# A change to a kernel

A Trainium2 kernel in raw Bass. Each change is traced through the code before it is run; then its result is given, and at the end why.

## The inputs

From the reference program:

~~~python
kernel_name = 'mk_gnn_ffn_d1_gnn_r8_9b7e7c'
~~~

The reference program's inputs, by name, type and shape:

~~~text
x: float32 [1250, 768]
src: int32 [21250]
dst: int32 [21250]
L0_gnn_W1: float32 [1024, 768]
L0_gnn_att_src1: float32 [8, 128]
L0_gnn_att_dst1: float32 [8, 128]
L0_gnn_b1: float32 [1024]
L0_gnn_W2: float32 [768, 1024]
L0_gnn_att_src2: float32 [1, 768]
L0_gnn_att_dst2: float32 [1, 768]
L0_gnn_b2: float32 [768]
L0_ffn_fc1_w: float32 [384, 768]
L0_ffn_fc1_b: float32 [384]
L0_ffn_fc2_w: float32 [768, 384]
L0_ffn_fc2_b: float32 [768]
L0_ffn_gate_pair: float32 [6, 2, 768]
L0_ffn_atom_in_w: float32 [5, 384, 768]
L0_ffn_atom_in_b: float32 [5, 384]
L0_ffn_atom_out_w: float32 [5, 768, 384]
L0_ffn_atom_out_b: float32 [5, 768]
L0_ffn_balance_bias: float32 [6, 2]
~~~

## The kernel

This version passes the check below. Parts that the changes do not touch are left out, as marked.

~~~python
from contextlib import ExitStack
import concourse.bass as bass
from concourse import mybir
F32 = mybir.dt.float32
F32R = mybir.dt.float32r
F16 = mybir.dt.float16
I32 = mybir.dt.int32
ACT = mybir.ActivationFunctionType
ALU = mybir.AluOpType
RMAX = bass.bass_isa.ReduceOp.max
N, D = 1250, 768
H, C = 8, 128
HC = H * C
FH = 384
NE = 21250
NP = 125
NT = N // NP
NG = NT // 2
GW = 2 * NP
# ... lines 20 to 23 left out
NW = NT * SUB
# ... lines 25 to 30 left out
KD, KC, KF = D // 128, HC // 128, FH // 128
# ... lines 32 to 37 left out
SLOPE = 0.2
EPS = 1e-16
LN_EPS = 1e-5
# ... lines 41 to 46 stand in the diff
ROWT = FUSED - 1
ROWN = ROWT * NP
WH = HC + 2 * H
THIRDS = ((6, 0, 352), (7, 352, 704), (5, 704, WH))
HALVES = ((6, 0, 512), (7, 512, HC))
LOGIT0 = HC - 704
TURNED = 256
CUT = 112
ROWS = ((0, CUT), (CUT, NP))
TWO = 16 * len(ROWS)
# ... lines 57 to 62 left out
def ds(start, size):
    return bass.ds(start, size)
def alone(engine):
    engine.nop(nofuse=True)
# ... lines 67 to 69 left out
def at(hh, k, lag):
    kk = k - lag
    return (kk // NG) % 2, kk % NG, 2 * NG * hh + kk, 2 * hh + kk // NG
# ... lines 73 to 82 left out
def turned_bank(first, step, b):
    return (FIRST_TBANK if first and step == 0 else TBANK)[b]
def down_bank(i, j):
    return 2 if (i, j) == (NG - 1, 1) else 6
def gnn_ffn_kernel(nc, x, src_cols, dst_cols, dst_rows, W1, W1T, as1T, ad1T, b1c, W2, W2T, as2T, ad2T,
                   b2, fc1T, fc1b, fc2T, fc2b, gate_pair, atom_inT, atom_inb, atom_outT, atom_outb,
                   balance, out):
# ... lines 90 to 95 stand in the diff
        def sb(name, shape, dt=F32, where=ctx):
            return where.enter_context(nc.sbuf_tensor(name, shape, dt))
        def sem(name):
            return ctx.enter_context(nc.semaphore(name))
        ident = sb("ident", [128, 128])
        zeros16 = sb("zeros16", [NP, 128], F16)
        att1 = sb("att1", [C, 2, H])
        att2 = sb("att2", [128, 2, KD])
        attz = sb("attz", [C, H, 2 * H])
# ... lines 105 to 108 left out
        b1_sb = sb("b1_sb", [C, H])
        fc1b_sb = sb("fc1b_sb", [128, KF])
        tiny = sb("tiny", [NP, 1])
        powers = sb("powers", [NP, 4])
        as1c = sb("as1c", [NP, 2])
# ... lines 114 to 119 stand in the diff
        w_ctx.close()
        w_ctx = ExitStack()
        atom_w = [sb(f"atom_w{i}", [128, KD * FH], F32, w_ctx) for i in range(2)]
        tok_ctx = ExitStack()
        gp = sb("gp", [NCLS, 2, D], F32, tok_ctx)
        tok_ctx.close()
        tok_ctx = ExitStack()
        bo = sb("bo", [NCLS, 2, D], F32, tok_ctx)
        tok_ctx.close()
        tok_ctx = ExitStack()
        cw = sb("cw", [NCLS, 2, D], F32, tok_ctx)
        tok_ctx.close()
        w_ctx.close()
        w_ctx = ExitStack()
# ... lines 134 to 183 left out
        LC = sb("LC", [NP, NT, N])
# ... lines 185 to 206 left out
        whole = ExitStack()
        xT = [sb(f"xT{p}", [128, KD, NP], F32, whole) for p in range(2)]
        whole.close()
        xT_lo = [sb(f"xT_lo{p}", [128, KD, NP], F32R, p1) for p in range(2)]
        xT_first = sb("xT_first", [128, KD, NP], F32, p1)
        h1st = [sb(f"h1st{p}", [NP, HC], F32, p1) for p in range(2)]
# ... lines 213 to 215 left out
        p1.close()
        p3 = ExitStack()
        asb = [sb("asb0", [128, 2, N], F32, p3), None]
# ... lines 219 to 225 stand in the diff
        rden = [sb(f"rden{q}", [NP, NT], F32, p3) for q in range(2)]
        h1s = [sb(f"h1s{q}", [NP, NT, C], F32, p3) for q in range(2)]
        rrow = sb("rrow", [NT, H, NP + 3], F32, p3)
# ... lines 229 to 235 stand in the diff
        p4 = ExitStack()
        w2_ctx = ExitStack()
        w2_hi = sb("w2_hi", [128, KC, D + 2], F32R, w2_ctx)
        w2_ctx.close()
        x2 = [sb(f"x2_{j}", [NP, D], F32, p4) for j in range(2)]
        fc1_sb = sb("fc1_sb", [128, KD, FH], F32, p4)
        whole = ExitStack()
        fc2_sb = sb("fc2_sb", [128, KF, D], F32, whole)
        whole.close()
        fc2_lo = sb("fc2_lo", [128, KF, D], F32R, p4)
        pad5 = sb("pad5", [128, 16], F32, p4)
        hi_ctx = ExitStack()
        h1Tt_hi = [sb(f"h1Tt_hi{p}", [C, H, NP], F32R, hi_ctx) for p in range(2)]
# ... lines 249 to 254 left out
        L5 = [sb(f"L5_{j}", [NP, N], F32, p4) for j in range(2)]
        LCt = sb("LCt", [NP, N], F32, p4)
        as2 = sb("as2", [NP, N], F32, p4)
        h2_lo = sb("h2_lo", [NP, NT, D], F32R, p4)
        as2c = [sb(f"as2c{p}", [NP, 1], F32, p4) for p in range(2)]
        mx5 = sb("mx5", [NP, 2], F32, p4)
        nm5 = sb("nm5", [NP, 2], F32, p4)
        den5 = sb("den5", [NP, 2], F32, p4)
        dn5 = sb("dn5", [NP, 2], F32, p4)
        rden5 = sb("rden5", [NP, 2], F32, p4)
# ... lines 265 to 285 left out
        bank = [ctx.enter_context(nc.psum_tensor(f"bank{b}", [128, 512], F32)) for b in range(8)]
# ... lines 287 to 297 left out
        logit_full, logit_rows, column_full, logit_done, h1_full, h1_out = (
            sem(n) for n in ("logit_full", "logit_rows", "column_full", "logit_done", "h1_full", "h1_out"))
# ... lines 300 to 312 left out
        head_first = sem("head_first")
        head_in = [sem(f"head_in{q}") for q in range(2)]
        asb_in = [sem(f"asb_in{q}") for q in range(2)]
        nadh_done, stt_done, max_done, nm_ready = (sem(n) for n in ("nadh_done", "stt_done", "max_done", "nm_ready"))
        exp_done, tb_full, tb_evac, agg_done = (sem(n) for n in ("exp_done", "tb_full", "tb_evac", "agg_done"))
        dn_done, rden_ready, rden_turned, rden_rows = (
            sem(n) for n in ("dn_done", "rden_ready", "rden_turned", "rden_rows"))
        agg_out, rden_stored, scaled, relu_done = (sem(n) for n in ("agg_out", "rden_stored", "scaled", "relu_done"))
        rd_first, rd_in = sem("rd_first"), [sem(f"rd_in{p}") for p in range(2)]
# ... lines 322 to 330 stand in the diff
        x2f_done = [sem(f"x2f_done{j}") for j in range(2)]
        hid_full, gelu_done, ffn_full = sem("hid_full"), sem("gelu_done"), sem("ffn_full")
# ... lines 333 to 339 left out
        pick_zero, pick_done, gate_step, cls_done, cls_stored = (
            sem(n) for n in ("pick_zero", "pick_done", "gate_step", "cls_done", "cls_stored"))
# ... lines 342 to 347 stand in the diff
        def _(sp):
            def load_x(t):
                for a, b in ROWS:
                    sp.dma_start(xin[t % 2][a:b, :], x[t * NP + a:t * NP + b, :]).then_inc(x_in[t % 2], 16)
            def store_lc(t):
                sp.wait_ge(lc_done, t + 1)
                flat = lc_d.rearrange("n m -> (n m)")[t * NP * N:(t + 1) * NP * N]
                for a, b in ROWS:
                    sp.dma_start(flat.rearrange("(w p r) -> p w r", w=SUB, p=NP)[a:b, :, :],
                                 LCw[t % 2][a:b, :].rearrange("p (w r) -> p w r", w=SUB)).then_inc(lc_stored[t % 2], 16)
            def load_lc(t):
                sp.wait_ge(lc_stored[t % 2], TWO * (t // 2 + 1))
                for a, b in ROWS:
                    sp.dma_start(LC[a:b, t, :], lc_d[t * NP + a:t * NP + b, :]).then_inc(lc_in[t // 2], 16)
# ... lines 362 to 384 left out
                load_lc(i - 1)
            def load_features(q, h):
# ... lines 387 to 392 stand in the diff
                             ).then_inc(asb_in[q], 16)
            sp.wait_ge(rows_stored, 16)
# ... lines 395 to 399 left out
            for p in range(2):
                sp.wait_ge(h1_stored[p], TWO * (NG - 1))
            sp.wait_ge(xn_ready, NT)
            for a, b in ROWS:
                sp.dma_start(h1s[0][a:b, 0:8, :], h1_d[0:FIRST, 0:C].rearrange("(s p) c -> p s c", p=NP)[a:b, :, :]
                             ).then_inc(head_first, 16)
            sp.wait_ge(h1_stored[0], TWO * NG)
            for a, b in ROWS:
                sp.dma_start(h1s[0][a:b, 8, :], h1_d[FIRST:FIRST + NP, 0:C][a:b, :]).then_inc(head_first, 16)
            store_lc(9)
            load_lc(8)
            for p in range(2):
                sp.wait_ge(h1_stored[p], TWO * NG)
            load_lc(9)
# ... lines 414 to 419 stand in the diff
                load_w2n(k)
            def store_reciprocals(m, h, rows, t0, t1):
                sp.wait_ge(rden_rows, m + 1)
                sp.dma_start(rden_d[ds(h, 1), t0 * NP:t1 * NP].rearrange("a (t n) -> (a t) n", t=t1 - t0),
                             rows.rearrange("t a n -> t (a n)")).then_inc(rden_stored, 16)
            def store_even(hh):
                store_reciprocals(3 * hh, 2 * hh, rrow[:, ds(2 * hh, 1), 0:NP], 0, NT)
            def store_odd_first(hh):
                store_reciprocals(3 * hh + 1, 2 * hh + 1, rrow[0:LATE, ds(2 * hh + 1, 1), 0:NP], 0, LATE)
            def store_odd_last(hh):
                store_reciprocals(3 * hh + 2, 2 * hh + 1, rlast[:, ds(hh, 1), 0:NP], LATE, NT)
            with sp.Fori(0, H // 2 - 1) as hh:
                for q in range(2):
                    if q == 1:
                        store_odd_first(hh)
                    sp.wait_ge(stt_done, NT * (2 * hh + q) + NT)
                    load_logits(q, 2 * hh + q + 2)
                    (store_even, store_odd_last)[q](hh)
                    sp.wait_ge(agg_done, NG * (2 * hh + q) + NG)
# ... lines 439 to 441 left out
            def load_reciprocals(t):
# ... lines 443 to 445 left out
                sp.dma_start(to[:, :, :], rden_d.rearrange("(a h) n -> a h n", a=1)[:, :, t * NP:(t + 1) * NP]
                             .to_broadcast([C, H, NP])).then_inc(rd_first if t < 2 else rd_in[t % 2], 16)
# ... lines 448 to 453 left out
            sp.wait_ge(max_done, NT * H)
# ... lines 455 to 457 left out
            sp.wait_ge(agg_out, NG * H)
            for p in range(2):
# ... lines 460 to 466 stand in the diff
                first = NCLS if i == j == 0 else 0
                t = 2 * i + j
# ... lines 469 to 521 left out
            for a, b in ROWS:
                sp.dma_start(out[N - GW + a:N - GW + b, :], x2f[0][a:b, :]).then_inc(out_stored[0], 16)
# ... lines 524 to 528 left out
            sp.wait_ge(out_stored[0], TWO * NG)
            sp.wait_ge(out_stored[1], TWO * (NG + 1))
            sp.wait_ge(cls_stored, 16)
        @block.gpsimd
        def _(pool):
# ... lines 534 to 552 left out
            def scale_by_sums(t):
                p = t % 2
                pool.wait_ge(sq_ready, t)
                pool.tensor_scalar(var[p][:, :], mv[p][:, 1:2], 1.0 / D, LN_EPS, ALU.mult, ALU.add).then_inc(rstd_ready, 1)
                pool.wait_ge(rstd_ready, 2 * t)
                pool.tensor_tensor(rstd[:, t:t + 1], var[p][:, :], powers[:, 0:1], ALU.pow).then_inc(rstd_ready, 1)
                if t not in CENTRED:
                    pool.wait_ge(rstd_ready, 2 * t + 1)
                    pool.wait_ge(xn_ready, 1)
                    pool.tensor_scalar(nmr[p][:, :], stats[p][:, 0, 0:1], rstd[:, t:t + 1], None, ALU.mult
                                       ).then_inc(nmr_ready, 1)
# ... lines 564 to 571 stand in the diff
            pool.wait_ge(logit_rows, 2 * (NT - FUSED))
            pool.wait_ge(rows_stored, 16)
            pool.dma_start(row_d[:, :, ROWN:N], rows1[:, :, ROWN:N]).then_inc(rows_stored, 16)
            def load_x5(n):
                for a, b in ROWS:
                    pool.dma_start(x5[a:b, :], x[n * NP + a:n * NP + b, :]).then_inc(x5_in, 16)
            def add_bias(n):
                pool.wait_ge(x5_in, TWO * (n + 1))
                pool.tensor_tensor(x5[:, :], x5[:, :], b2_sb[0:NP, :], ALU.add).then_inc(xb_done, 1)
            def start_out(n):
                i, j = n // 2, n % 2
                if i > 0:
                    pool.wait_ge(out_stored[j], TWO * i)
                pool.tensor_tensor(x2f[j][:, :], x2[j][:, :], fc2b_sb[0:NP, :], ALU.add).then_inc(x2f_done[j], 1)
# ... lines 586 to 597 left out
            pool.wait_ge(agg_done, NG * H)
            pool.wait_ge(agg_out, NG * H)
# ... lines 600 to 611 left out
        def _(act):
# ... lines 613 to 616 left out
            act.wait_ge(edges_in, 3 * TWO)
# ... lines 618 to 620 left out
            act.dma_start(w1n_sb[:, :, :], W1.rearrange("(h c) d -> c h d", c=C)).then_inc(w1n_in, 16)
            def normalise(t):
# ... lines 623 to 625 left out
                act.activation(xn[p][:, :], xin[p][:, :], ACT.Identity, bias=nmr[p][:, 0:1],
                               scale=rstd[:, t:t + 1]).then_inc(xn_ready, 1)
# ... lines 628 to 642 left out
            def log_counts(t):
                act.wait_ge(cnt_full, t + 1)
                freed(act, lc_stored[t % 2], TWO * (t // 2))
                for b in range(3):
                    c0, c1 = b * 2 * GW, min((b + 1) * 2 * GW, SUB * GW)
                    last = act.activation(LCw[t % 2][:, c0:c1], bank[b][0:NP, 0:c1 - c0], ACT.Ln,
                                          bias=tiny[:, 0:1], scale=2.0)
                last.then_inc(ln_done, 1)
            def features_out(t):
# ... lines 652 to 654 left out
                scale = 1.0
                if t in CENTRED:
                    act.wait_ge(rstd_ready, 2 * t + 1)
                    scale = rstd[:, t:t + 1]
                if t == NT - 1:
                    act.activation(h1s[0][:, t, :], bank[pieces[0][0]][0:NP, 0:C], ACT.Copy, scale=1.0
                                   ).then_inc(head_in[0], TWO)
# ... lines 662 to 670 left out
                c.then_inc(h1_out, 1)
            def centre_first():
                act.wait_ge(stat_step, 3)
                act.activation(xn[0][:, :], xin[0][:, :], ACT.Identity, bias=nmr[0][:, 0:1], scale=1.0).then_inc(xn_ready, 1)
            def means(t):
                p = t % 2
                act.wait_ge(x_in[p], TWO * (t // 2 + 1))
                act.wait_ge(stat_step, 4)
                freed(act, xt_full, t - 1)
                act.activation(xn[p][:, :], xin[p][:, :], ACT.Identity, bias=0.0, scale=1.0,
                               accum_out=mv[p][:, 0:1]).then_inc(mean_step, 1)
                act.wait_ge(mean_step, 2 * t - 1)
                act.activation(stats[p][:, 0, 0:1], mv[p][:, 0:1], ACT.Copy, scale=-1.0 / D).then_inc(mean_step, 1)
                act.wait_ge(mean_step, 2 * t)
            def centre(t):
# ... lines 686 to 690 left out
                act.activation(xin[p][:, :], xn[p][:, :], ACT.Square, accum_out=mv[p][:, 1:2]).then_inc(sq_ready, 1)
            def squares(t):
                p = t % 2
                freed(act, rstd_ready, 2 * t - 4)
                act.activation(xn[p][:, :], xin[p][:, :], ACT.Square, bias=stats[p][:, 0, 0:1], scale=1.0,
                               accum_out=mv[p][:, 1:2]).then_inc(sq_ready, 1)
            def store_h1(t):
                act.wait_ge(h1_out, t + 1)
                for a, b in ROWS:
                    act.dma_start(h1_d[t * NP + a:t * NP + b, :], h1st[t % 2][a:b, :]).then_inc(h1_stored[t % 2], 16)
# ... lines 701 to 706 left out
            for k in range(KD):
                act.wait_ge(w1_in[k // 2], 16)
                act.copy(w1_hi[:, k, 0:HC], w1_sb[:, k, 0:HC]).then_inc(w1_hi_done, 1)
# ... lines 710 to 718 left out
            rows_turned(2)
            means(3)
# ... lines 721 to 726 stand in the diff
                if i + 1 < NT:
# ... lines 728 to 733 stand in the diff
                    if i + 4 < NT:
                        load_x(i + 4)
                elif i + 2 < NT:
# ... lines 737 to 742 left out
                    log_counts({2: 2, 3: 3, 5: 6, 6: 7}[i])
            def exp(hh, k, first=False, last=False):
# ... lines 745 to 754 stand in the diff
                lag = 1
                if (first and k < lag) or (last and k - lag >= 2 * NG):
                    return
                q, g, n, h = at(hh, k, lag)
                for b in range(5):
# ... lines 760 to 768 stand in the diff
                    return
                m, h, q, t0, t1 = b
                act.wait_ge(rden_turned, m + 1)
                to = rlast[:, ds(hh if k else hh + -1, 1), 0:NP] if (t0, t1) == (LATE, NT) else None
                if to is None:
                    to = rrow[t0:t1, ds(h, 1), 0:NP]
                act.copy(to.rearrange("t a n -> t (a n)"), bank[4][0:t1 - t0, 0:NP]).then_inc(rden_rows, 1)
            def sums_out(hh, k, first=False, last=False):
                lag = 3
                if (first and k < lag) or (last and k - lag >= 2 * NG):
                    return
                q, g, n, h = at(hh, k, lag)
                if first and k == lag:
                    for p in range(2):
                        act.wait_ge(h1_stored[p], TWO * NG)
                    act.wait_ge(rows_stored, 32)
                act.wait_ge(agg_done, n + 1)
                act.copy(hT[:, ds(h, 1), g * GW:(g + 1) * GW].rearrange("c h n -> c (h n)"),
                         bank[2 + (k - lag) % 2][:, 0:GW]).then_inc(agg_out, 1)
            def step(hh, k, **at_end):
                evac(hh, k, **at_end)
                exp(hh, k, **at_end)
                rows_out_of(hh, k, **at_end)
                sums_out(hh, k, **at_end)
# ... lines 793 to 804 left out
            act.wait_ge(stt_done, NT * H)
            def w2_higher(ks):
                for k in ks:
                    act.copy(w2_hi[:, k, :], w2_sb[:, k, :]).then_inc(hi_done, 1)
# ... lines 809 to 814 left out
            def tile_of_hT(p, i):
# ... lines 816 to 818 left out
                act.copy(h1Tt_hi[p][:, :, :], hT[:, :, ds((2 * i + p) * NP, NP)]).then_inc(tile_ready, 1)
# ... lines 820 to 832 left out
            act.wait_ge(max_done, NT * H)
            for p in range(2):
                act.wait_ge(lc_stored[p], TWO * NG)
            act.wait_ge(agg_out, NG * H)
            act.wait_ge(agg_done, NG * H)
# ... lines 838 to 842 left out
            def slope_5(n):
# ... lines 844 to 847 left out
                    act.wait_ge(h2b_done, n + 1)
                act.activation(L5[j][:, :], as2[:, :], ACT.Identity, bias=nad2[:, n:n + 1], scale=SLOPE
# ... lines 850 to 856 stand in the diff
                for b in range(5):
                    act.wait_ge(t5_full, 5 * i + b + 1)
                    if b == 0 and not first:
                        act.wait_ge(agg_done, NG * H + 2 * i)
                    act.copy(PT5_hi[:, 2 * b:2 * b + 2, :],
                             bank[T5BANK[i][b]][0:NP, 0:2 * GW].rearrange("p (s n) -> p s n", s=2)).then_inc(t5_high, 1)
            def ffn_5(i, tokens=False):
                for c in range(3):
                    act.wait_ge(y_full, 3 * i + c + 1)
                    act.copy(yT[:, 2 * c:2 * c + 2, :, :], bank[YBANK[c]][:, 0:2 * GW]
                             .rearrange("p (k j n) -> p k j n", k=2, j=2)).then_inc(y_evac, 1)
                if tokens:
                    act.wait_ge(y_evac, 3)
                    act.copy(tokT[:, :, :], yT[:, :, 0, 0:TOK]).then_inc(tokT_done, 1)
                def gelu(to, m):
                    return act.activation(to[:, m, :], bank[6 + m // 2][:, (m % 2) * GW:(m % 2 + 1) * GW], ACT.Gelu,
                                          bias=fc1b_sb[:, m:m + 1], scale=1.0)
# ... lines 874 to 881 left out
            def split_fc2():
                act.wait_ge(ffn_in, 32)
                for m in range(KF):
                    act.copy(fc2_hi[:, m, :], fc2_sb[:, m, :]).then_inc(hi_done, 1)
            def units_out(part):
                for c in range(0, len(UNITS[part]), 4):
                    rows, at0 = TOK * min(4, len(UNITS[part]) - c), c // 4 * PIECE
                    last = act.copy(pre[0:rows, at0:at0 + PIECE], bank[7][0:rows, UNIT0 + at0:UNIT0 + at0 + PIECE])
                last.then_inc(pre_done, 1)
            def hidden_of_atoms(part):
                act.wait_ge(units_turned, part + 1)
                for c, u in enumerate(UNITS[part]):
                    at0 = TOK * (c % 4)
                    g = act.activation(hid[:, u, :], bank[c // 4][:, at0:at0 + NCLS], ACT.Gelu,
                                       bias=atom_b[:, u:u + 1], scale=1.0)
# ... lines 897 to 926 left out
            act.activation(lg[2][:, :], lg[1][:, :], ACT.Exp).then_inc(gate_exp, 1)
# ... lines 928 to 941 left out
        def _(pe):
# ... lines 943 to 995 left out
            def logit_products(t):
                j = t - FUSED
                pe.wait_ge(xT_ready, t + 1)
                if j == 0:
                    pe.wait_ge(h1_out, FUSED)
# ... lines 1001 to 1010 left out
            def logit_turn(t):
                if t == 0:
                    pe.wait_ge(col_done, 1)
                else:
                    pe.wait_ge(h1_out, t + 1)
# ... lines 1016 to 1018 left out
            def spread_last(j):
                pe.wait_ge(as1c_out, j + 1)
                pe.wait_ge(xT_ready, NT)
                if j == 0:
                    pe.wait_ge(h1_out, FUSED)
# ... lines 1024 to 1028 left out
            def products(t, parts=(0, 1, 2), pieces=None, count=None):
# ... lines 1030 to 1034 left out
                for part, (rows, weights) in enumerate(((xT_hi, w1_hi), (xT_hi, w1_lo), (xT_lo, w1_hi))):
# ... lines 1036 to 1039 left out
                    for b, c0, c1 in pieces or (THIRDS if t < FUSED else HALVES):
# ... lines 1041 to 1044 left out
                        elif part == 0:
                            pe.wait_ge(h1_out, t)
# ... lines 1047 to 1092 left out
            pe.wait_ge(h1_out, 1)
# ... lines 1094 to 1125 left out
            def turn_bank(hh, k, b, first=False, last=False):
                lag = 1
                if (first and k < lag) or (last and k - lag >= 2 * NG):
                    return
                q, g, n, h = at(hh, k, lag)
                if b == 0:
                    pe.wait_ge(exp_done, n + 1)
                if first and k == lag and b == 3:
                    pe.wait_ge(row1_out, 1)
                if first and k == lag + 1 and b == 2:
# ... lines 1136 to 1141 stand in the diff
                    if k in (6, 8):
                        pe.wait_ge(watt_done, (4, 6)[k // 8])
                for s in range(2):
                    for j in range(2):
                        mm = pe.transpose(bank[turned_bank(first, k - lag, b)][0:NP, (2 * s + j) * NP:(2 * s + j + 1) * NP],
# ... lines 1147 to 1172 stand in the diff
                    return
                m, h, q, t0, t1 = b
                pe.wait_ge(rden_ready, m + 1)
                if not (first and k == NG):
                    pe.wait_ge(rden_rows, m)
                pe.transpose(bank[4][0:t1 - t0, 0:NP], rden[q][:, t0:t1], ident[0:NP, 0:NP]).then_inc(rden_turned, 1)
            def step(hh, k, **at_end):
# ... lines 1180 to 1187 stand in the diff
                    pe.wait_ge(w2n_in, 16 * KD)
                    pe.wait_ge(att_in, 16 * 2)
                    pe.wait_ge(tb_evac, NG * (k - 1))
# ... lines 1191 to 1195 left out
                if k == 8:
                    pe.wait_ge(tb_evac, NG * (k - 1))
# ... lines 1198 to 1210 left out
            pe.wait_ge(tb_evac, NG * NG * H)
# ... lines 1212 to 1232 left out
            pe.wait_ge(agg_out, NG * H)
# ... lines 1234 to 1310 left out
            def half_5(i, j, b):
# ... lines 1312 to 1317 left out
                if b == 1:
                    mm.then_inc(agg_done, 1)
# ... lines 1320 to 1425 left out
        def _(dve):
# ... lines 1427 to 1466 left out
            dve.tensor_scalar(qa[:, :], srcf[:, :], 1.0 / GW, 0.5 / GW - 0.5, ALU.mult, ALU.add).then_inc(edge_step, 1)
            dve.wait_ge(edge_step, 2)
            dve.tensor_scalar(qb[:, :], qa[:, :], 1.5 * 2.0 ** 23, None, ALU.add).then_inc(edge_step, 1)
            dve.wait_ge(edge_step, 3)
            dve.tensor_scalar(qc[:, :], qb[:, :], -1.5 * 2.0 ** 23, None, ALU.add).then_inc(edge_step, 1)
# ... lines 1472 to 1481 left out
            first, last = bank[2][0:1, 128:128 + NW], bank[2][0:1, 128 + NW:128 + 2 * NW]
# ... lines 1483 to 1509 left out
            def local_rows(t):
                dve.tensor_scalar(g16[t % 2][:, :], gcol[:, :], -float(t * SUB * NP), None, ALU.add).then_inc(g16_set, 1)
# ... lines 1512 to 1537 left out
            def mend(t):
                dve.wait_ge(ln_done, t + 1)
                v = LCw[t % 2][:, :]
                dve.scalar_tensor_tensor(v, v, 1e30, v, ALU.mult, ALU.min).then_inc(lc_done, 1)
            def first_column_out():
# ... lines 1543 to 1545 left out
                dve.tensor_scalar(nad1[:, :, 0], bank[5][0:NP, LOGIT0 + H:LOGIT0 + 2 * H], rstd[:, 0:1], SLOPE - 1.0,
                                  ALU.mult, ALU.mult).then_inc(col_done, 1)
            def column_scaled(t):
                dve.wait_ge(h1_out, t + 1)
                dve.tensor_scalar(nad1[:, :, t], cols[t % 2][:, H:2 * H], SLOPE - 1.0, None, ALU.mult).then_inc(col_done, 1)
            def rows_of(t):
                dve.wait_ge(rows_full, t + 1)
                turned = bank[4][0:H, TURNED:TURNED + NP]
                dve.tensor_copy(rows1[:, 0, t * NP:(t + 1) * NP], turned)
                dve.tensor_scalar(rows1[:, 1, t * NP:(t + 1) * NP], turned, SLOPE, None, ALU.mult).then_inc(rows_out, 1)
# ... lines 1556 to 1609 left out
            for k in range(KD):
# ... lines 1611 to 1615 left out
                dve.tensor_tensor(w1_lo[:, k, 0:HC], w1_sb[:, k, 0:HC], w1_hi[:, k, 0:HC].bitcast(F32),
                                  ALU.subtract).then_inc(w1_lo_done, 1)
# ... lines 1618 to 1623 left out
            turned = bank[5][:, 256:256 + 2 * H * KD].rearrange("p (k c) -> p k c", k=KD)
            dve.tensor_copy(watt1[:, :, :], turned)
            dve.tensor_copy(w1_hi[:, :, HC:WH], turned).then_inc(watt_done, 1)
# ... lines 1627 to 1672 left out
            def reciprocals(hh, k, first=False, last=False):
# ... lines 1674 to 1678 left out
                dve.tensor_scalar(dn[q][:, t0:t1], den[q][:, t0:t1], EPS, None, ALU.add).then_inc(dn_done, 1)
                dve.wait_ge(dn_done, m + 1)
                dve.reciprocal(rden[q][:, t0:t1], dn[q][:, t0:t1]).then_inc(rden_ready, 1)
            def logits(hh, k, first=False, last=False):
# ... lines 1683 to 1693 left out
                for j in range(2):
# ... lines 1695 to 1697 left out
                    elif k == 1:
                        dve.wait_ge(lc_stored[0], TWO * NG)
                    dve.scalar_tensor_tensor(L[r][:, :], asb[q][0:NP, 1, :], nadh[q][:, t:t + 1], asb[q][0:NP, 0, :],
                                             ALU.add, ALU.max).then_inc(stt_done, 1)
                reciprocals(hh, k, first=first)
                for j in range(2):
                    r, t = (2 * k + j) % 4, 2 * g + j
                    dve.wait_ge(stt_done, 2 * n + (j + 1))
# ... lines 1706 to 1719 stand in the diff
                    watt2_out()
            for k in range(2 * NG):
                step(0, k, first=True)
# ... lines 1723 to 1725 left out
            with dve.Fori(1, H // 2) as hh:
                for k in range(2 * NG):
                    step(hh, k)
            def w2_lower(ks):
                for k in ks:
                    dve.wait_ge(hi_done, k + 1)
                    dve.tensor_tensor(w2_lo[:, k, :], w2_sb[:, k, :], w2_hi[:, k, :].bitcast(F32), ALU.subtract
                                      ).then_inc(lo_done, 1)
            def scale(p, i):
# ... lines 1735 to 1738 left out
                dve.wait_ge(agg_out, NG * (H - 1) + 1 + i)
                part = hT[:, :, ds((2 * i + p) * NP, NP)]
                by = rdA if isinstance(i, int) and i == 0 else rdT
                dve.tensor_tensor(part, part, by[p][:, :, :], ALU.mult).then_inc(scaled, 1)
            def finish(p):
                dve.wait_ge(scaled, p + 1)
                for h in range(H):
# ... lines 1746 to 1751 stand in the diff
                scale(p, 0)
                finish(p)
            w2_lower(range(0, KC))
            for p in range(2):
                dve.wait_ge(lc_stored[p], TWO * NG)
            def h2_out(p, i):
                t = 2 * i + p
                dve.wait_ge(h2a_done, t + 1)
                last = bank[2 * p + 1]
                dve.tensor_copy(as2c[p][:, :], last[0:NP, HALF:HALF + 1])
                dve.tensor_scalar(nad2[:, ds(t, 1)], last[0:NP, HALF + 1:HALF + 2], SLOPE - 1.0, None, ALU.mult)
# ... lines 1763 to 1767 left out
            def row_of(source, count, start, width):
                dve.wait_ge(row_full, count)
                dve.tensor_copy(as2[:, ds(start, width)], source[0:NP, 0:width]).then_inc(row_out, 1)
            def tile_row(p, i):
                row_of(bank[4 + p], 2 * i + (p + 1), (2 * i + p) * NP, NP)
            def tile_lower(p, i):
                dve.wait_ge(tile_ready, 2 * i + (p + 1))
                dve.tensor_tensor(h1Tt_lo[p][:, :, :], hT[:, :, ds((2 * i + p) * NP, NP)],
                                  h1Tt_hi[p][:, :, :].bitcast(F32), ALU.subtract).then_inc(tile_lo_done, 1)
# ... lines 1777 to 1785 left out
            with dve.Fori(1, NG - 1) as i:
# ... lines 1787 to 1790 left out
                scale(1, i + 1)
# ... lines 1792 to 1794 left out
            row_of(bank[6], NT - 2, N - GW, GW)
            row_of(bank[5], NT - 1, N - GW - NP, NP)
            def lower_5(i):
                for b in range(5):
                    dve.wait_ge(t5_high, 5 * i + b + 1)
                    dve.tensor_tensor(PT5_lo[:, 2 * b:2 * b + 2, :],
                                      bank[T5BANK[i][b]][0:NP, 0:2 * GW].rearrange("p (s n) -> p s n", s=2),
# ... lines 1802 to 1827 stand in the diff
                    c = slice(b * HALF, (b + 1) * HALF)
                    s = dve.scalar_tensor_tensor(x2[j][:, c], bank[2 + 2 * j + b][0:NP, 0:HALF], rden5[:, j:j + 1],
                                                 x5[:, c], ALU.mult, ALU.add)
# ... lines 1831 to 1839 left out
                dve.tensor_scalar(var5[j][:, :], mv5[j][:, 1:2], LN_EPS, None, ALU.add).then_inc(ln_step, 1)
# ... lines 1841 to 1843 left out
                dve.tensor_scalar(y5[j][:, :], x2[j][:, :], mv5[j][:, 0:1], rstd5[j][:, 0:1],
                                  ALU.subtract, ALU.mult).then_inc(y_ready, 1)
# ... lines 1846 to 2015 left out
~~~

## The check

Each version is built for the chip and then run in the instruction-level simulator with its race detector on. The run must end, and the outputs must be finite and agree with the reference within bounds. A version can fail by a data race, a semaphore race, a deadlock, NaN or inf, wrong values, a read of memory that it has not written, or a refusal by the build. The simulator fills memory that was never written with NaN and refuses most reads of bytes that still belong to an earlier tile.

## Change 1, to the kernel above

~~~diff
--- before.py
+++ after.py
@@ -41,6 +41,9 @@
 NORM_EPS = 1e-12
 FLOOR = -1e29
 LATE = 6
+BATCHES = 3 * H // 2
+PART = 2
+HL = HC - C
 FIRST = 8 * NP
 FUSED = NT - 2
 CENTRED = range(0, FUSED)
@@ -90,6 +93,7 @@
     h1_d = nc.dram_tensor("h1_scratch", (N, HC), F32).ap()
     row_d = nc.dram_tensor("src_logit_rows", (H, 2, N), F32).ap()
     lc_d = nc.dram_tensor("log_count_scratch", (N, N), F32).ap()
+    parts_d = nc.dram_tensor("parts_scratch", (2, NP, HL), F32).ap()
     rden_d = nc.dram_tensor("reciprocal_scratch", (H, N), F32).ap()
     ctx = ExitStack()
     with ctx:
@@ -114,6 +118,9 @@
         plan = sb("plan", [1, 2 * NT], I32)
         w_ctx = ExitStack()
         w1n_sb = sb("w1n_sb", [C, H, D], F32, w_ctx)
+        w_ctx.close()
+        w_ctx = ExitStack()
+        parted = sb("parted", [NP, 2, HL], F32R, w_ctx)
         w_ctx.close()
         w_ctx = ExitStack()
         w2n_sb = sb("w2n_sb", [128, KD, HC], F32, w_ctx)
@@ -219,7 +226,7 @@
         L = [sb(f"L{r}", [NP, N], F32, p3) for r in range(4)]
         asb[1] = sb("asb1", [128, 2, N], F32, p3)
         nadh = [sb(f"nadh{q}", [NP, NT], F32, p3) for q in range(2)]
-        mx = [sb(f"mx{q}", [NP, NT], F32, p3) for q in range(2)]
+        pad_mx = sb("pad_mx", [NP, 2 * 16], F32, p3)
         nm = [sb(f"nm{q}", [NP, NT], F32, p3) for q in range(2)]
         den = [sb(f"den{q}", [NP, NT], F32, p3) for q in range(2)]
         dn = [sb(f"dn{q}", [NP, NT], F32, p3) for q in range(2)]
@@ -229,7 +236,10 @@
         rlast = sb("rlast", [NT - LATE, H // 2, NP + 3], F32, p3)
         wrow2 = sb("wrow2", [2, HC], F32, p3)
         rdA = [sb(f"rdA{p}", [C, H, NP], F32, p3) for p in range(2)]
-        pad3 = sb("pad3", [128, 4064 - 2 * H * NP - 512], F32, p3)
+        h1p = [sb(f"h1p{q}", [NP, 2, C], F32R, p3) for q in range(2)]
+        PT_hi = [sb(f"PT_hi{p}", [NP, GW], F32R, p3) for p in range(2)]
+        PT_lo = [sb(f"PT_lo{p}", [NP, GW], F32R, p3) for p in range(2)]
+        pad3 = sb("pad3", [128, 4064 - 2 * H * NP - 512 - 1512 - 16], F32, p3)
         PT = [sb(f"PT{s}", [NP, NT, GW], F32, p3) for s in range(2)]
         hT = sb("hT", [C, H, N], F32, p3)
         p3.close()
@@ -322,9 +332,8 @@
         tile_ready, h2_full, h2a_done, h2b_done = (sem(n) for n in ("tile_ready", "h2_full", "h2a_done", "h2b_done"))
         row_full, row_out = sem("row_full"), sem("row_out")
         lct_in, bo_in, t5_high = sem("lct_in"), sem("bo_in"), sem("t5_high")
-        slope5, stt5, max5 = sem("slope5"), sem("stt5"), sem("max5")
+        slope5 = sem("slope5")
         t5_full, t5_evac, y_full, y_evac = sem("t5_full"), sem("t5_evac"), sem("y_full"), sem("y_evac")
-        dn5_done, rden5_done = sem("dn5_done"), sem("rden5_done")
         x5_in, xb_done = sem("x5_in"), sem("xb_done")
         x2_done = [sem(f"x2_done{j}") for j in range(2)]
         ln_step, y_ready = sem("ln_step"), sem("y_ready")
@@ -342,6 +351,8 @@
         gate_exp, gate_root = sem("gate_exp"), sem("gate_root")
         hi_done, lo_done, tile_lo_done = sem("hi_done"), sem("lo_done"), sem("tile_lo_done")
         w1_hi_done, w1_lo_done, xT_lo_done = sem("w1_hi_done"), sem("w1_lo_done"), sem("xT_lo_done")
+        parted_done, parts_stored = sem("parted_done"), sem("parts_stored")
+        part_high, lower_done = sem("part_high"), sem("lower_done")
         powers_set, rstd5_ready = sem("powers_set"), sem("rstd5_ready")
         block = ctx.enter_context(nc.Block())
         @block.sync
@@ -387,6 +398,9 @@
                 for a, b in ROWS:
                     sp.dma_start(h1s[q][a:b, :, :], h1_d[:, ds(h * C, C)].rearrange("(s p) c -> p s c", p=NP)[a:b, :, :]
                                  ).then_inc(head_in[q], 16)
+                    sp.dma_start(h1p[q][a:b, :, :].bitcast(F32),
+                                 parts_d[:, :, ds(h * C + -C, C)].rearrange("l p c -> p l c")[a:b, :, :]
+                                 ).then_inc(head_in[q], 16)
             def load_logits(q, h):
                 row = row_d[ds(h, 1), :, :].rearrange("a b n -> a (b n)")
                 sp.dma_start(asb[q][:, :, :].rearrange("p b n -> p (b n)"), row.to_broadcast([128, 2 * N])
@@ -414,6 +428,7 @@
             sp.wait_ge(rows_stored, 32)
             sp.wait_ge(xt_full, NT)
             load_logits(1, 1)
+            sp.wait_ge(parts_stored, TWO)
             load_features(1, 1)
             sp.wait_ge(wattp, 1)
             for k in range(KD):
@@ -460,7 +475,7 @@
                 sp.wait_ge(lc_stored[p], TWO * NG)
             def lc_load(n):
                 if n > 0:
-                    sp.wait_ge(max5, n)
+                    sp.wait_ge(max_done, NT * H + n)
                 for a, b in ROWS:
                     sp.dma_start(LCt[a:b, :], lc_d[n * NP + a:n * NP + b, :]).then_inc(lct_in, 16)
             def out_store(i, j):
@@ -564,8 +579,17 @@
             pool.wait_ge(powers_set, 2)
             pool.wait_ge(stat_step, 4)
             pool.tensor_tensor(rstd[:, 0:1], var[0][:, :], powers[:, 0:1], ALU.pow).then_inc(rstd_ready, 1)
+            def part_features():
+                pool.tensor_tensor(parted[:, 1, :], h1st[PART % 2][:, C:HC], parted[:, 0, :].bitcast(F32), ALU.subtract
+                                   ).then_inc(parted_done, 1)
+                pool.wait_ge(parted_done, 1)
+                for a, b in ROWS:
+                    pool.dma_start(parts_d.rearrange("l p c -> p l c")[a:b, :, :], parted[a:b, :, :].bitcast(F32)
+                                   ).then_inc(parts_stored, 16)
             for t in range(1, NT):
                 scale_by_sums(t)
+                if t == PART + 3:
+                    part_features()
             pool.wait_ge(rows_out, ROWT)
             pool.dma_start(row_d[:, :, 0:ROWN], rows1[:, :, 0:ROWN]).then_inc(rows_stored, 16)
             pool.wait_ge(rows_out, FUSED)
@@ -721,6 +745,8 @@
             centre(3)
             load_x(5)
             for i in range(2, NT):
+                if i - 1 == PART + 2:
+                    act.wait_ge(parted_done, 1)
                 features_out(i - 1)
                 if i in (2, 5):
                     log_counts({2: 1, 5: 5}[i])
@@ -728,6 +754,9 @@
                     rows_turned(i + 1)
                 if i in (4, 7, 8):
                     log_counts({4: 4, 7: 8, 8: 9}[i])
+                if i - 1 == PART:
+                    act.wait_ge(h1_out, PART + 1)
+                    act.copy(parted[:, 0, :], h1st[PART % 2][:, C:HC])
                 if i + 2 in CENTRED:
                     means(i + 2)
                     centre(i + 2)
@@ -745,10 +774,10 @@
                 if last:
                     return
                 q, g, n, h = at(hh, k, 0)
-                act.wait_ge(nm_ready, n + 1)
                 for j in range(2):
                     r, t = (2 * k + j) % 4, 2 * g + j
-                    e = act.activation(L[r][:, :], L[r][:, :], ACT.Exp, bias=nm[q][:, t:t + 1], scale=1.0,
+                    act.wait_ge(max_done, 2 * n + (j + 1))
+                    e = act.activation(L[r][:, :], L[r][:, :], ACT.Exp, bias=nm[q][:, t:t + 1], scale=-1.0,
                                        accum_out=den[q][:, t:t + 1])
                 e.then_inc(exp_done, 1)
             def evac(hh, k, first=False, last=False):
@@ -760,9 +789,13 @@
                     act.wait_ge(tb_full, NG * n + b + 1)
                     if b == 0 and not (first and k - lag < 2):
                         act.wait_ge(agg_done, n + -1)
-                    act.copy(PT[(k - lag) % 2][:, 2 * b:2 * b + 2, :],
-                             bank[turned_bank(first, k - lag, b)][0:NP, 0:2 * GW].rearrange("p (s n) -> p s n", s=2)
-                             ).then_inc(tb_evac, 1)
+                    turned = bank[turned_bank(first, k - lag, b)]
+                    if b == PART // 2 and not (first and k - lag < NG):
+                        act.copy(PT_hi[(k - lag) % 2][:, :], turned[0:NP, 0:GW]).then_inc(part_high, 1)
+                        act.copy(PT[(k - lag) % 2][:, PART + 1, :], turned[0:NP, GW:2 * GW]).then_inc(tb_evac, 1)
+                    else:
+                        act.copy(PT[(k - lag) % 2][:, 2 * b:2 * b + 2, :],
+                                 turned[0:NP, 0:2 * GW].rearrange("p (s n) -> p s n", s=2)).then_inc(tb_evac, 1)
             def rows_out_of(hh, k, first=False, last=False):
                 b = batch(hh, k, first)
                 if b is None:
@@ -850,7 +883,7 @@
                                ).then_inc(slope5, 1)
             def exp_5(n):
                 j = n % 2
-                act.wait_ge(nm_ready, NG * H + n + 1)
+                act.wait_ge(nm_ready, n + 1)
                 act.activation(L5[j][:, :], L5[j][:, :], ACT.Exp, bias=nm5[:, j:j + 1], scale=1.0,
                                accum_out=den5[:, j:j + 1]).then_inc(exp_done, 1)
             def evac_5(i, first=False):
@@ -1136,6 +1169,8 @@
                     pe.wait_ge(h1_out, NT)
                 if b == 0 and not (first and k == lag):
                     pe.wait_ge(tb_evac, NG * n)
+                if b == PART // 2 and not (first and k - lag <= NG):
+                    pe.wait_ge(lower_done, n + -NG)
                 if first and b == 4:
                     if k == lag:
                         pe.wait_ge(logit_done, NT - FUSED)
@@ -1147,26 +1182,32 @@
                                           L[(2 * (k - lag) + j) % 4][:, (2 * b + s) * NP:(2 * b + s + 1) * NP],
                                           ident[0:NP, 0:NP])
                 mm.then_inc(tb_full, 1)
-            def aggregate(hh, k, b, first=False, last=False):
+            def aggregate(hh, k, first=False, last=False):
                 lag = 2
                 if (first and k < lag) or (last and k - lag >= 2 * NG):
                     return
                 q, g, n, h = at(hh, k, lag)
-                if b == 0:
-                    pe.wait_ge(tb_evac, NG * n + NG)
-                    if first and k == lag:
-                        pe.wait_ge(head_first, 2 * TWO)
-                    elif g == 0:
+                p = (k - lag) % 2
+                pe.wait_ge(tb_evac, NG * n + NG)
+                if first and k == lag:
+                    pe.wait_ge(head_first, 2 * TWO)
+                elif g == 0:
+                    pe.wait_ge(head_in[q], 2 * TWO * (hh + q) + TWO * (1 - q))
+                if not (first and k - lag < 2):
+                    pe.wait_ge(agg_out, n + -1)
+                sums = bank[2 + p][:, 0:GW]
+                plain = first and k - lag < NG
+                for s in range(NT):
+                    if first and k == lag and s == 8:
                         pe.wait_ge(head_in[q], TWO * (hh + 1))
-                    if not (first and k - lag < 2):
-                        pe.wait_ge(agg_out, n + -1)
-                if first and k == lag and b == 4:
-                    pe.wait_ge(head_in[q], TWO * (hh + 1))
-                for s in range(2 * b, 2 * b + 2):
-                    mm = pe.matmul(bank[2 + (k - lag) % 2][:, 0:GW], h1s[q][:, s, :], PT[(k - lag) % 2][:, s, :],
-                                   start=(s == 0), stop=(s == NT - 1))
-                if b == 4:
-                    mm.then_inc(agg_done, 1)
+                    if plain or s != PART:
+                        mm = pe.matmul(sums, h1s[q][:, s, :], PT[p][:, s, :], start=(s == 0), stop=(plain and s == NT - 1))
+                if not plain:
+                    pe.wait_ge(lower_done, n + (1 - NG))
+                    pe.matmul(sums, h1p[q][:, 0, :], PT_hi[p][:, :], start=False, stop=False)
+                    pe.matmul(sums, h1p[q][:, 1, :], PT_hi[p][:, :], start=False, stop=False)
+                    mm = pe.matmul(sums, h1p[q][:, 0, :], PT_lo[p][:, :], start=False, stop=True)
+                mm.then_inc(agg_done, 1)
             def turn_reciprocals(hh, k, first=False, last=False):
                 b = batch(hh, k, first)
                 if b is None:
@@ -1180,8 +1221,7 @@
                 for b in range(5):
                     turn_bank(hh, k, b, **at_end)
                 turn_reciprocals(hh, k, **at_end)
-                for b in range(5):
-                    aggregate(hh, k, b, **at_end)
+                aggregate(hh, k, **at_end)
             pe.wait_ge(ln_done, NT)
             for k in range(2 * NG):
                 if k == 6:
@@ -1706,14 +1746,23 @@
                     if first and k < NG and j == 0:
                         dve.wait_ge(lc_in[g], 2 * TWO)
                     alone(dve)
-                    dve.tensor_tensor_reduce(out=L[r][:, :], in0=L[r][:, :], in1=LC[:, t, :], scale=1.0,
-                                             scalar=-3e38, op0=ALU.add, op1=ALU.max,
-                                             accum_out=mx[q][:, t:t + 1]).then_inc(max_done, 1)
-                dve.wait_ge(max_done, 2 * n + 2)
-                dve.tensor_scalar(nm[q][:, 2 * g:2 * g + 2], mx[q][:, 2 * g:2 * g + 2], FLOOR, -1.0,
-                                  ALU.max, ALU.mult).then_inc(nm_ready, 1)
+                    dve.tensor_tensor_reduce(out=L[r][:, :], in0=L[r][:, :], in1=LC[:, t, :], scale=-1.0,
+                                             scalar=-FLOOR, op0=ALU.add, op1=ALU.min,
+                                             accum_out=nm[q][:, t:t + 1]).then_inc(max_done, 1)
+            def lower_part(hh, k, first=False, last=False):
+                lag = 1
+                if (first and k - lag < NG) or (last and k - lag >= 2 * NG):
+                    return
+                q, g, n, h = at(hh, k, lag)
+                p = (k - lag) % 2
+                dve.wait_ge(part_high, n + (1 - NG))
+                if not (first and k - lag < NG + 2):
+                    dve.wait_ge(agg_done, n + -1)
+                dve.tensor_tensor(PT_lo[p][:, :], bank[turned_bank(first, k - lag, PART // 2)][0:NP, 0:GW],
+                                  PT_hi[p][:, :].bitcast(F32), ALU.subtract).then_inc(lower_done, 1)
             def step(hh, k, **at_end):
                 logits(hh, k, **at_end)
+                lower_part(hh, k, **at_end)
                 if at_end.get("first") and k == 6:
                     wrow2_out()
                 if at_end.get("first") and k == 8:
@@ -1746,6 +1795,7 @@
                     part = hT[:, h, p * NP:(p + 1) * NP]
                     r = dve.tensor_scalar(part, part, b1_sb[:, h:h + 1], 0.0, ALU.add, ALU.max)
                 r.then_inc(relu_done, 1)
+            step(H // 2 - 1, 2 * NG, last=True)
             reciprocals(H // 2 - 1, 2 * NG, last=True)
             dve.wait_ge(bias_in, 16 * 2)
             for p in range(2):
@@ -1802,26 +1852,26 @@
                                       PT5_hi[:, 2 * b:2 * b + 2, :].bitcast(F32), ALU.subtract).then_inc(t5_evac, 1)
             def reciprocals_5(i):
                 dve.wait_ge(exp_done, NG * H + 2 * i + 2)
-                dve.tensor_scalar(dn5[:, :], den5[:, :], EPS, None, ALU.add).then_inc(dn5_done, 1)
-                dve.wait_ge(dn5_done, i + 1)
-                dve.reciprocal(rden5[:, :], dn5[:, :]).then_inc(rden5_done, 1)
+                dve.tensor_scalar(dn5[:, :], den5[:, :], EPS, None, ALU.add).then_inc(dn_done, 1)
+                dve.wait_ge(dn_done, BATCHES + i + 1)
+                dve.reciprocal(rden5[:, :], dn5[:, :]).then_inc(rden_ready, 1)
             def mask_5(n):
                 j = n % 2
                 dve.wait_ge(slope5, n + 1)
-                dve.tensor_tensor(L5[j][:, :], L5[j][:, :], as2[:, :], ALU.max).then_inc(stt5, 1)
-                dve.wait_ge(stt5, n + 1)
+                dve.tensor_tensor(L5[j][:, :], L5[j][:, :], as2[:, :], ALU.max).then_inc(stt_done, 1)
+                dve.wait_ge(stt_done, NT * H + n + 1)
                 dve.wait_ge(lct_in, TWO * (n + 1))
                 alone(dve)
                 dve.tensor_tensor_reduce(out=L5[j][:, :], in0=L5[j][:, :], in1=LCt[:, :], scale=1.0,
                                          scalar=-3e38, op0=ALU.add, op1=ALU.max,
-                                         accum_out=mx5[:, j:j + 1]).then_inc(max5, 1)
-                dve.wait_ge(max5, n + 1)
+                                         accum_out=mx5[:, j:j + 1]).then_inc(max_done, 1)
+                dve.wait_ge(max_done, NT * H + n + 1)
                 dve.tensor_scalar(nm5[:, j:j + 1], mx5[:, j:j + 1], FLOOR, -1.0, ALU.max, ALU.mult).then_inc(nm_ready, 1)
             def norm_5(i, j, first=False):
                 n = 3 * (2 * i + j)
                 dve.wait_ge(agg_done, NG * H + 2 * i + (j + 1))
                 dve.wait_ge(xb_done, 2 * i + (j + 1))
-                dve.wait_ge(rden5_done, i + 1)
+                dve.wait_ge(rden_ready, BATCHES + i + 1)
                 if not first:
                     dve.wait_ge(x2f_done[j], i)
                 for b in range(2):
~~~

### Trace

1. Hunks in order.
 - Constants `BATCHES`=12, `PART`=2, `HL`=896.
 - DRAM `parts_d` [2,125,896].
 - SBUF `parted` in the `w_ctx` overlay.
 - `mx` becomes `pad_mx`.
 - `h1p`, `PT_hi`, `PT_lo` are carved from `pad3`.
 - Four layer-two semaphores go and four new ones come.
 - SP: `load_features` gains a DMA, plus waits on `parts_stored` and `max_done`.
 - Pool: `part_features`.
 - ACT: copy into `parted`, new `exp` waits and scale, split `evac`, and `exp_5` count.
 - PE: a wait in `turn_bank`, and `aggregate` rewritten.
 - DVE: negated reduce, `lower_part`, a last `step`, and renumbered waits in the `_5` helpers.

2. Softmax sign. The reduce now forms -(L+LC), and its min, seeded with 1e29, lands in `nm`. That equals the old max(mx, FLOOR)·(-1). `exp` uses `scale=-1.0, bias=nm`, so the exponent is L+LC minus the floored maximum, as before. ACT waits `max_done, 2 * n + (j + 1)`: n=0 gives 1 and 2, n=39 gives 79 and 80. Each wait covers the reduce that wrote that `L[r]` and `nm` column.

3. Renumbered counts.
 - `nm_ready` now rises only in `mask_5`, so `n + 1` in `exp_5` fits.
 - `stt_done` and `max_done` reach NT*H=80 in the head loops, and layer two adds n+1.
 - `dn_done` and `rden_ready` get three batches per pair of heads over four pairs, which is 12=`BATCHES`; layer two adds i+1.
 - All increments of each come from DVE in order, so no other increment can meet these waits.

4. `parted` lifetime.
 - ACT copies `parted[:, 0, :]` at i=3 after `h1_out` 3. It overlays `w1n_sb`; whether that buffer is dead rests partly on left-out lines, although tile 2's products need attention columns already in `w1_hi`.
 - The copy has no increment. Pool runs `part_features` after `scale_by_sums(5)`, which waits `sq_ready` 5. ACT issues that Square in `centre(5)`, later in the same i=3 trip. The PSUM page of the Trainium skill calls ScalarE's queue strict FIFO, and an engine-attached update fires on completion, so the copy is covered.
 - Pool waits its own `parted_done` before the DMAs.

5. `h1st[0]` reuse. Tile 4 overwrites it in `features_out(4)` at i=5. Before that call, `if i - 1 == PART + 2` waits `parted_done`. Pool needs only `sq_ready` 5, raised at i=3, so no cycle forms. SP waits `parts_stored` 32 before its first `parts_d` load and before the printed `load_w2n` overlays `parted`. These uses close.

6. `head_in` counts. `load_features` now adds 4*16=64. For q=1 the waits are 64*(hh+1): 64, 128 and so on. For q=0 ACT first gives 32, so 64*hh+32 gives 32 at hh=0 and 96 at hh=1. The first trip waits 32 before s=8. Head 1 reads columns h*C-C=0 and head 7 reads 768:896, inside 896. Reuse of `h1p[q]` follows `agg_done, NG * (2 * hh + q) + NG`.

7. `lower_done` by hand. Split steps are n=5..39; after step n the count is n-4. `aggregate` waits n+(1-5)=n-4: n=5 gives 1, n=39 gives 35. `turn_bank` at b=1 waits n-5, the lower of step n-1: n=6 gives 1. At n=5 no earlier lower exists and the wait is skipped. `part_high` counts match.

8. Slots. `PT_lo[p]` at n=7 waits `agg_done` 6, so aggregate 5 has read it; n=5 and 6 are first uses. `PT_hi` is guarded by ACT's `agg_done, n + -1` at b=0, and that aggregate waited for DVE's reading of `PT_hi`. Ten steps per trip keep the parity across trips.

9. Is there a cycle among the engines? At step n, DVE does logits n, then lower n-1. ACT evacuates n-1, then does exp n. PE turns n-1, which needs lower n-2 from the previous DVE step, then aggregates n-2. Each wait points to an earlier step or to an already issued piece. The tail `step(H // 2 - 1, 2 * NG, last=True)` supplies lower 39. `logits` accepts `last`, but its early lines are left out, so its return there is not printed.

10. PSUM around the split bank. ACT copies `turned[0:NP, 0:GW]` with `part_high`, then copies columns GW:2*GW of the same bank. After `part_high` DVE reads 0:GW of that bank. Can the two reads overlap? Nothing orders them. The PSUM page of the Trainium skill says ScalarE and VectorE reads of one bank and quadrant collide, even at disjoint columns. The bytes are disjoint and neither access writes, so an ordinary data race is absent. A detector that models bank collisions of reads would stop here. The older `lower_5` follows a whole-bank ACT copy, so it is not a precedent.

11. Operands. `aggregate` mixes F32 and F32R matmuls in one accumulation, start at s=0 and stop at the last product. The omitted slice s=2 is replaced by hi·hi, lo·hi and hi·lo; only lo·lo is lost. `h1p` arrives by HWDGE through F32 views on both sides, so no cast occurs. Its values were rounded when ACT and Pool wrote `parted` as F32R. GpSimd touches only SBUF there, and DVE takes one PSUM input.

12. Space. The added data is 512+1000=1512 floats, and `pad3` drops by 1528. Growth is about nil apart from allocator rounding. Early users of the p1 bytes that `h1p` overlays are finished: SP has waited all `h1_stored` and `xt_full`. Some phase-four placements are left out.

13. Weighing. Counts and values close on printed lines, and buffer reuse does apart from the left-out lines named in steps 4 and 12. The riskiest new access is DVE's read of the split bank beside ACT's second copy. The PE overwrite of that bank is closed by `pe.wait_ge(lower_done, n + -NG)`, while the read pair remains a possible bank conflict. The forecast is a pass, with that conflict as the main doubt.

Verdict before the run: it passes the check (chance of passing: 64 in 100).

### Result

The version failed with a data race.

~~~text
PsumBankConflict: PSUM bank conflict (core 0): DVE READ(bank1) and the earlier Activation READ(bank1) both use PSUM bank 1, partitions 0-31, and nothing orders them: the earlier instruction is Activation instruction #231 and engine DVE is only synchronized with Activation instructions through #230.
Prior Instruction I-1049 : ACT TensorCopy out=[dt.float32@PT1_set+750:[[2500, 125], [1, 250]]] in=[dt.float32@bank1_set+250:[[512, 125], [1, 250]]]  update:S[tb_evac]++1
Current Instruction I-9297 : DVE TensorTensor wait:S[part_high]>=1 out=[dt.float32r@PT_lo1_set:[[250, 125], [1, 250]]] in=[dt.float32@bank1_set:[[512, 125], [1, 250]], dt.float32@PT_hi1_set:[[250, 125], [1, 250]]] op=AluOpType.subtract  update:S[lower_done]++1
~~~

## Trying a fix

Step 10 found this fault. Activation #231, I-1049, reads bank1 from column 250 and raises `tb_evac`. DVE's I-9297 reads columns 0:250 after `part_high` reaches 1, which `PT_hi`'s copy, #230, supplies. The `part_high` increment must therefore follow both copies.

~~~diff
--- before.py
+++ after.py
@@ -792,6 +792,6 @@
                     turned = bank[turned_bank(first, k - lag, b)]
                     if b == PART // 2 and not (first and k - lag < NG):
+                        act.copy(PT[(k - lag) % 2][:, PART + 1, :], turned[0:NP, GW:2 * GW]).then_inc(tb_evac, 1)
                         act.copy(PT_hi[(k - lag) % 2][:, :], turned[0:NP, 0:GW]).then_inc(part_high, 1)
-                        act.copy(PT[(k - lag) % 2][:, PART + 1, :], turned[0:NP, GW:2 * GW]).then_inc(tb_evac, 1)
                     else:
                         act.copy(PT[(k - lag) % 2][:, 2 * b:2 * b + 2, :],
~~~

With the copies exchanged, `part_high` rises on ACT's last read of the split bank, so DVE's wait covers both reads. All counts stay. `tb_evac` now rises before `PT_hi` is written, but its printed PE waits count whole steps of NG, whose last copy, b=4, follows `PT_hi` on ACT. No space changes. The remaining risk is a later fault that the early stop hid, in the tail or the second layer. Chance of passing: 80 in 100.

The patched version passed the check.

The run confirms that the exchange cures the fault; the patched version was not run on a chip. It gives up only the overlap of DVE's subtraction with the second copy, which was the conflict itself. "must therefore follow both copies" is too strong: DVE could instead have waited for the second copy's `tb_evac` increment.

## Why change 1 failed

ScalarE and VectorE may not read one PSUM bank and quadrant at once, even at disjoint columns; the PSUM page of the Trainium skill says so, and the check's message reports such a pair with nothing to order it. Before change 1, each turned bank had one `act.copy` in the head loops, and the printed lines of DVE's `step` read none of those banks.

On a chip, reads that did overlap would raise `PSUM_COLLISION` and mostly return wrong data, as that page measured. This kernel was not run on a chip.

The trace in hindsight. Step 10 found the exact pair, wrote "Nothing orders them", and cited the page that forbids it, yet did not count it as the fault. It assumed that "an ordinary data race is absent" left only a detector that might not model bank collisions, although the check's race outcome covers a PSUM bank conflict. Step 13 then kept it as "a possible bank conflict" and forecast a pass.

The message rules out an ordering wait in the left-out lines of `logits`. In `lower_part` itself, the `agg_done` wait reaches only older work and is skipped at n=5. An order check needs no actual overlap in time.

Step 10's remark on `lower_5` was right: `t5_high` follows the whole copy. The patched version keeps the split, and its pass agrees with the count in step 7, since the order of the two copies changes no value of `part_high` or `lower_done`.

To carry over. Two accesses by different engines to one PSUM bank and quadrant must be ordered, reads and disjoint columns included. When one engine's PSUM evacuation is split into two instructions, check that another engine's access to that bank is ordered against each of them.
